# A change to a kernel

A Trainium2 kernel in raw Bass. Each change is traced through the code before it is run; then its result is given, and at the end why.

## The inputs

From the reference program:

~~~python
kernel_name = 'mk_metaformer_d2_conv_nhwc768_r4_4c4161'
~~~

The reference program's inputs, by name, type and shape:

~~~text
x: float32 [8, 16, 16, 192]
L0_conv_qkv_w: float32 [576, 192]
L0_conv_qkv_b: float32 [576]
L0_conv_proj_w: float32 [192, 192]
L0_conv_proj_b: float32 [192]
L0_conv_rel_pos_h: float32 [27, 16]
L0_conv_rel_pos_w: float32 [27, 16]
L0_ffn_in_weight: float32 [768, 192]
L0_ffn_in_bias: float32 [768]
L0_ffn_out_weight: float32 [768, 192]
L1_conv_w1: complex64 [4, 48, 48]
L1_conv_b1: complex64 [4, 48]
L1_conv_w2: complex64 [4, 48, 48]
L1_conv_b2: complex64 [4, 48]
L1_conv_Wb: float32 [192, 192]
L1_conv_bb: float32 [192]
L1_ffn_gate_w: float32 [8, 192]
L1_ffn_w1: float32 [8, 192, 768]
L1_ffn_b1: float32 [8, 768]
L1_ffn_w2: float32 [8, 768, 192]
L1_ffn_b2: float32 [8, 192]
~~~

## The kernel

This version passes the check below. Parts that the changes do not touch are left out, as marked.

~~~python
from contextlib import ExitStack
import concourse.bass as bass
from concourse import mybir
F32 = mybir.dt.float32
BF16 = mybir.dt.bfloat16
I32 = mybir.dt.int32
ALU = mybir.AluOpType
ACT = mybir.ActivationFunctionType
X = mybir.AxisListType.X
ds = bass.ds
P = 128
NIMG = 8
SIDE = 16
TOK = SIDE * SIDE
NTOK = NIMG * TOK
NT = NTOK // P
D = 192
C = 96
WS = 14
WIN = WS * WS
NH = 12
HD = 16
# ... lines 23 to 29 left out
HALF = 64
KROWS = HALF + 48
AUG = 48
HID = 768
HT = HID // P
FREQ = SIDE * (SIDE // 2 + 1)
FT = FREQ // 2
NE = 8
NTILE = 39
CAP = NTOK + P
FREE = NE * CAP
GROUPS = NT // 4
DX = D + 4
XB = 4
W1W = HT * P + HT // 2 * P + HT
BIG = -1.0e30
DOWN, UP = 122144, 181376
MAX_AHEAD = 10
# ... lines 48 to 52 left out
INVERT_AT = 2
TURN_AT = 6
PRODUCT_AT = {3: 0, 4: 1, 6: 2, 8: 3}
def metaformer(nc, a, out):
    with ExitStack() as ctx:
# ... lines 58 to 63 left out
        ps = ctx.enter_context(nc.psum_tensor("ps", [P, 8, 512], F32))
# ... lines 65 to 68 left out
        xs_d = dram("xs_d", (FREE + P, DX))
        x = sb("x", [P, NT, D])
        ident = sb("ident", [P, P])
# ... lines 72 to 111 left out
        def memory(offset, end):
            pos = [offset]
            def place(name, shape, dt=F32):
                t = nc.alloc_sbuf_tensor_at(name, shape, dt, offset=pos[0])
                size = 4
                for n in shape[1:]:
                    size *= n
                pos[0] += -(-size // 32) * 32
                assert pos[0] <= end
                return t
            return place
        w1e = sb("w1e", [P, NE, W1W])
        w2e = sb("w2e", [P, NE, HT, D])
        b2e = sb("b2e", [P, NE, D])
        up = memory(UP, 229376)
# ... lines 127 to 129 left out
        wout = up("wout", [P, HT, D])
        xt = up("xt", [C + 1, 2, 512])
        wb = up("wb", [C + 1, 2, D])
        dft = up("dft", [P, 2, 2 * FREQ])
# ... lines 134 to 138 left out
        down = memory(DOWN, UP)
        xn = down("xn", [P, 4, D])
        xf = down("xf", [C, 2, 2, 2, FREQ])
        y1 = down("y1", [C, 2, 2, 2, FREQ])
# ... lines 143 to 148 stand in the diff
        rev = down("rev", [P, 4, NE])
        step128 = down("step128", [P, NE, 40])
# ... lines 151 to 157 stand in the diff
        rstd4 = down("rstd4", [P, 4])
        g = {n: down("g_" + n, [P, 4, NE]) for n in
             ("logit", "sub", "exp", "prob", "eq", "one1", "one2", "rest", "both", "tot", "cum", "slot", "t")}
        v4 = {n: down("v_" + n, [P, 4]) for n in ("max", "sum", "rsum", "m1", "k1", "m2", "k2", "den", "rden",
                                                  "w1", "w2", "s1", "s2")}
        v8 = {n: down("e_" + n, [P, NE]) for n in ("next", "cnt", "padded", "end")}
        next_i = down("next_i", [P, NE], I32)
        above = down("above", [P, NE, 40])
        ended = down("ended", [P, 40, NE])
# ... lines 167 to 178 stand in the diff
        ys = over_ht("ys", [P, 2, D])
        yb = over_ht("yb", [P, D])
        names = ("spare_ok x_in0 x_in1 x_in2 x_in3 ident_in rel_in w1_in w2_in w3_in "
                 "stat_ok aggr_ok var_ok sd_ok rstd_ok ones_ok zero_ok "
                 "n1 t1 xt1_ok q1_ps k1_ps v1_ps q1_ok k1_ok v1_ok k1_out0 k1_out1 q1_out kp_out "
                 "rel_ps relh_ok relw_ok rel_out0 rel_out1 low_ok k1_low q1_low c_low0 c_low1 "
                 "const_in lb0 lb1 lf0 lf1 v_pair "
                 "m_ps m_red m_turned m_row_ok m_in t_ps t_exp pv o_zero o_tr o_rec o_nrm o_ok o_out o_last0 o_last1 "
# ... lines 187 to 197 stand in the diff
        def keys_stored(eng):
            for k in range(2):
                eng.wait_ge(s[f"k1_out{k}"], 1 + 16 * 4 * (NIMG // 2))
            eng.wait_ge(s["kp_out"], 64)
        def rel_copies(eng, copy, r):
            kind = r % 2
            out_ = rels[:, kind, :].rearrange("p (b t) -> p b t", b=NIMG)
            for j in range(4):
                eng.wait_ge(s["rel_ps"], 4 * r + j + 1)
                bank = ps[0:84, 4 * kind + j, :]
                if kind == 0:
                    rows = bank.rearrange("p (r x) -> p r x", r=4)
                    n = NIMG * WS
                    copy(out_[:, :, 4 * WS * j:4 * WS * (j + 1)].rearrange("p b (r w) -> p r b w", r=4),
                         rows[:, :, 0:n].rearrange("p r (b w) -> p r b w", b=NIMG), "relh_ok")
                    copy(out_[:, :, MAINC + 8 * j:MAINC + 8 * (j + 1)].rearrange("p b (r w) -> p r b w", r=4),
                         rows[:, :, n:P].rearrange("p r (b w) -> p r b w", b=NIMG), "relh_ok")
# ... lines 215 to 229 left out
        def _(sp):
            for name in from_one:
                sp.sem_inc(s[name], 1)
# ... lines 233 to 236 left out
            sp.dma_start(ident[:], a["ident"]).then_inc(s["ident_in"], 16)
# ... lines 238 to 248 left out
            sp.dma_start(xs_d[FREE:, :], a["free_rows"]).then_inc(s["free_in"], 16)
            with sp.Fori(0, NIMG // 2) as it:
                for u in range(2):
                    sp.wait_ge(s["k1_low"], 1 + 2 * it + u + 1)
                    for gq in range(2):
                        sp.dma_start(k_d[0][gq * C:(gq + 1) * C, ds(PAD0 + KBLK * u + it * (2 * KBLK), KBLK)],
                                     kst[:, u, gq, :]).then_inc(s[f"k1_out{u}"], 16)
                        sp.dma_start(k_d[1][gq * C:(gq + 1) * C, ds(PAD0 + KBLK * u + it * (2 * KBLK), KBLK)],
# ... lines 257 to 274 left out
            def load_pair(p, n, low, queries_keys=True, positions=True):
                Q, K = (qb, kb) if low else (qa, ka)
                for e in range(2):
                    r = e * HALF
                    sq = s[("lb" if low else "lf") + str(n)]
                    if queries_keys:
                        sp.dma_start(Q[r:r + HD, n, :], q_d[low][ds(HD * e + 2 * HD * p, HD), :]).then_inc(sq, 16)
                        sp.dma_start(K[r:r + HD, n, :], k_d[low][ds(HD * e + 2 * HD * p, HD), :]).then_inc(sq, 16)
                    if positions:
                        for kind in range(2):
                            sp.dma_start(Q[r + HD + WS * kind:r + HD + WS * (kind + 1), n, :],
                                         rel_d[low][kind][ds(WS * e + 2 * WS * p, WS), :]).then_inc(sq, 16)
# ... lines 287 to 304 left out
            for e in range(2):
                for kind in range(2):
                    first = e * HALF + HD + WS * kind
                    sp.dma_start(qb[first:first + WS, 0, :], lowr[WS * e:WS * e + WS, kind, :]
# ... lines 309 to 321 left out
            def store_outputs(p, to_dram):
                sp.wait_ge(s["o_ok"], 1 + 2 * p + 2)
                for par in range(2):
                    for e in range(2):
# ... lines 326 to 329 left out
                        else:
                            first = HD * e + 2 * HD * p - C
                            dst = ao[first:first + HD, 1, :]
# ... lines 333 to 347 left out
            for k in range(2):
                sp.wait_ge(s["o_ok"], 1 + 2 * (NPAIR - 1) + k + 1)
                for par in range(2):
                    for e in range(2):
                        r = HALF * par + 32 * e
                        rows = slice(C - 2 * HD + HD * e, C - HD + HD * e)
                        dst = ao[rows, 1, 4 * TOK * k:4 * TOK * (k + 1)].rearrange("p (q par t) -> p q par t", q=2, par=2)
                        sp.dma_start(dst[:, :, par, :], ot[r:r + HD, k, :].rearrange("p (q t) -> p q t", q=2)
                                     ).then_inc(s[f"o_last{k}"], 16)
            sp.wait_ge(s["o_out"], 1 + 64 * (NPAIR - 1))
# ... lines 358 to 364 stand in the diff
                sp.dma_start(w2e[:, e, :, :], a["w2e"][:, e, :, :]).then_inc(s["w3_in"], 16)
            sp.dma_start(b2e[:].rearrange("p e d -> p (e d)"), a["b2e"].broadcast_to([P, NE * D])).then_inc(s["w3_in"], 16)
            sp.wait_ge(s["res"], 1 + 3 * NT // 2)
            sp.dma_start(out[0:NT].rearrange("t p d -> p t d"), x[:]).then_inc(s["res_out"], 16)
            sp.dma_start(out[NT], a["free_rows"][:, 0:D]).then_inc(s["res_out"], 16)
            sp.wait_ge(s["g_run"], GROUPS + 1)
            for e in range(NE):
                first = sp.value_load(next_i[0:1, e:e + 1], min_val=0, max_val=FREE - P)
                sp.dma_start(xs_d[ds(first, P), :], a["free_rows"]).then_inc(s["free_in"], 16)
            def first_slot_of(j):
                return sp.value_load(tile_slot[0:1, ds(j, 1)], min_val=0, max_val=FREE)
            def load_rows(j, b, first=None):
                if first is None:
                    first = first_slot_of(j)
                sp.dma_start(xs[:, b, :], xs_d[ds(first, P), :]).then_inc(s[f"xs_in{b}"], 16)
            sp.wait_ge(s["g_tab"], 2)
            firsts = [first_slot_of(j) for j in range(XB)]
            sp.wait_ge(s["free_in"], 16 * (NE + 1))
            sp.wait_ge(s["sc"], 16 * 2 * NT)
            for j in range(XB):
                load_rows(j, j, firsts[j])
            rounds = NTILE // XB - 1
            with sp.Fori(0, rounds) as it:
                for u in range(XB):
                    sp.wait_ge(s["e_ys"], 1 + XB * it + u + 1)
                    load_rows(XB * it + XB + u, u)
            for j in range(XB * (rounds + 1), NTILE):
                sp.wait_ge(s["e_ys"], 1 + j - XB + 1)
                load_rows(j, j % XB)
        @block.gpsimd
        def _(pool):
# ... lines 396 to 412 left out
            def values(p, nbuf):
                for lo, hi, rows in ((0, 2 * NIMG, 98), (2 * NIMG, 3 * NIMG + 1, P)):
                    nc.gpsimd.tensor_copy(
                        vp[0:rows, nbuf, lo:hi, :, 0:HD],
                        v_all[0:rows, lo:hi, ds(p * 32, 32)].rearrange("p k (e d) -> p k e d", e=2)
# ... lines 418 to 441 left out
            nc.gpsimd.dma_start(ab2[:], a["ab2"].broadcast_to([FT, 4 * C])).then_inc(s["w2_in"], 16)
            pool.wait_ge(s["w2_in"], 16 * 13)
            late_op(nc.gpsimd.tensor_scalar(aw1[:, :, 2, :], aw1[:, :, 1, :], -1.0, None, ALU.mult))
            late_op(nc.gpsimd.tensor_scalar(aw2[:, :, 1, 0, :], aw2[:, :, 0, 1, :], -1.0, None, ALU.mult))
            with pool.Fori(0, NPAIR // 2 - 1) as it:
                for nbuf in range(2):
                    pool.wait_ge(s["pv"], 1 + 10 * it + 5 * nbuf + 5)
                    values(2 * it + 2 + nbuf, nbuf)
            for k in range(2):
# ... lines 451 to 476 stand in the diff
                nc.scalar.activation(dst, src, ACT.Copy).then_inc(s[done], 1)
            prepared = [0]
            def prepare(func):
# ... lines 480 to 493 left out
            def queries(i, u, first):
                act.wait_ge(s["q1_ps"], i + 1)
                copy(qt[:, :, ds(first, TOK)], ps[0:C, 2, :].rearrange("p (g t) -> p g t", g=2), "q1_ok")
            turned_image(0, 0)
            deviation(4, NT)
            with act.Fori(0, NIMG // 2 - 1) as it:
# ... lines 500 to 530 left out
            with act.Fori(0, NPAIR // 2 - 1) as it:
# ... lines 532 to 543 left out
            def gelus(it):
                for m in range(HT):
                    act.wait_ge(s["h_ps"], it * (HT // 2) + m // 2 + 1)
                    if m == 0:
                        act.wait_ge(s["f_ps"], 1 + it * 2)
                    nc.scalar.activation(ht[:, m, :], ps[:, 2 + m % 4, :], ACT.Gelu,
                                         bias=win[:, W1W - HT + m:W1W - HT + m + 1]).then_inc(s["h_ok"], 1)
            def spectrum(it, chunks=(0, 1)):
                for k in [2 * c + i for c in chunks for i in range(2)]:
                    act.wait_ge(s["a_x"], 1 + it * 4 + k + 1)
                    copy(xf[:, k // 2, k % 2, :, :].rearrange("p r f -> p (r f)"), ps[0:C, 2 + k, 0:2 * FREQ], "a_xf")
            def rectified(it):
                for k in range(4):
                    act.wait_ge(s["a_p1"], it * 4 + k + 1)
                    nc.scalar.activation(y1[:, k // 2, k % 2, :, :].rearrange("p i f -> p (i f)"),
                                         ps[0:C, 2 + k, 0:2 * FREQ], ACT.Relu,
# ... lines 560 to 570 left out
            def mixing(it):
                spectrum(it, (0,))
                root(it - 1)
                act.wait_ge(s["a_out"], 1 + it * 2)
                turned_tokens(it + GROUPS)
# ... lines 576 to 605 left out
            def gelu(j, u):
                act.wait_ge(s["e_h"], j + 1)
                for m in range(HT):
                    nc.scalar.activation(hts[:, u, m, :], ps[:, 1 + 2 * u + m % 2, m // 2 * P:(m // 2 + 1) * P],
                                         ACT.Gelu, bias=wst[:, u, W1W - HT + m:W1W - HT + m + 1]).then_inc(s["e_g"], 1)
            def turned(j):
                act.wait_ge(s["e_t"], j + 1)
# ... lines 613 to 624 left out
        def _(dve):
            def stats(t):
                nc.vector.bn_stats(stat[:, ds(t, 1), :], x[:, ds(t, 1), :]).then_inc(s["stat_ok"], 1)
# ... lines 628 to 632 left out
            def variances(n, lo, hi, eps):
# ... lines 634 to 638 left out
                nc.vector.tensor_scalar(rstd[:, lo:hi], mv[:, lo:hi, 1], eps, None, ALU.add).then_inc(s["var_ok"], 1)
# ... lines 640 to 661 left out
            def keys_values(i, u, outs, t2):
# ... lines 663 to 672 left out
                nc.vector.tensor_copy(v_all[:, ds(i + 2 * NIMG, 1), :], ps[:, 6:7, 0:D]).then_inc(s["v1_ok"], 1)
# ... lines 674 to 681 left out
            nc.vector.tensor_scalar(kpad[:], ps[0:C, 3, 0:2 * PAD0].rearrange("p (g t) -> p g t", g=2), HD ** -0.5, None,
                                    ALU.mult).then_inc(s["k1_ok"], 1)
# ... lines 684 to 715 left out
            def sums_out(p, k, step):
# ... lines 717 to 723 left out
                elif step == 2:
                    dve.wait_ge(s["o_rec"], done + 1)
                    nc.vector.tensor_tensor(by_block(onr[:])[:, :, 0:HD], by_block(ott[:])[:, :, 0:HD],
                                            rinv[:].unsqueeze(2).broadcast_to([P, 16, HD]), ALU.mult
# ... lines 728 to 733 left out
            def pair(p, n):
                first = p == 0
                for mu in range(MAX_AHEAD, 20):
                    step = mu - MAX_AHEAD - INVERT_AT
                    if 0 <= step < 4 and not first:
                        sums_out(p - 1, 1, step)
                    if p + 1 < NPAIR:
                        maxima(p + 1, 1 - n, mu)
                for mu in range(MAX_AHEAD):
                    if p + 2 < NPAIR:
                        maxima(p + 2, n, mu)
                    step = mu - MAX_AHEAD + 4
                    if step >= 0:
                        sums_out(p, 0, step)
# ... lines 748 to 756 left out
            for step in range(4):
                sums_out(NPAIR - 1, 1, step)
            def carry_wait():
                nc.vector.tensor_copy(carry4[:], ident[0:1, 0:1])
            def onto_residual(t, bank, made, group_tile=None):
                xi = x[:, ds(t, 2), :]
                nc.vector.tensor_tensor(xi, xi, ps[:, bank, 0:2 * D].rearrange("p (k d) -> p k d", k=2), ALU.add
# ... lines 764 to 767 left out
                for k in range(2):
                    if group_tile is None:
                        stats(t + k)
                    else:
                        nc.vector.bn_stats(st4[:, group_tile + k, :], x[:, ds(t + k, 1), :]).then_inc(s["n_stat"], 1)
# ... lines 773 to 791 left out
            with dve.Fori(0, GROUPS - 1) as it:
# ... lines 793 to 797 left out
            dve.wait_ge(s["t4"], 1 + GROUPS)
            normals(0)
            residual("f_ps", NT // 2, GROUPS - 1)
            variances(3, NT - 4, NT, 1e-6)
            inv_std(NT - 4, NT)
            def biases(it):
                for k in range(4):
                    dve.wait_ge(s["a_p2"], it * 4 + k + 1)
                    nc.vector.tensor_tensor(y2[:, k // 2, k % 2, :], ps[0:FT, 2 + k, 0:4 * C], ab2[:], ALU.add
                                            ).then_inc(s["a_y2"], 1)
            tt, red = nc.vector.tensor_tensor, nc.vector.tensor_reduce
# ... lines 809 to 813 left out
            def per8(v):
                return v.unsqueeze(2).broadcast_to([P, 4, NE])
# ... lines 816 to 819 left out
            def mixed(it):
                for k in range(2):
                    dve.wait_ge(s["a_out"], 1 + it * 2 + k + 1)
                    onto_residual(it * 4 + 2 * k, 6 + k, NT + it * 2 + k, 2 * k)
                dve.wait_ge(s["n_stat"], 4 * it + 4)
                carry_wait()
                for k in range(4):
# ... lines 827 to 843 stand in the diff
                link(group, red(v4["max"][:], g["logit"][:], X, ALU.max))
                link(group, tt(g["sub"][:], g["logit"][:], per8(v4["max"][:]), ALU.subtract))
                dve.wait_ge(s["g_exp"], group + 1)
                link(group, red(v4["sum"][:], g["exp"][:], X, ALU.add))
                link(group, nc.vector.reciprocal(v4["rsum"][:], v4["sum"][:]))
                link(group, tt(g["prob"][:], g["exp"][:], per8(v4["rsum"][:]), ALU.mult))
                def pick(p_, m, k_, one):
                    link(group, red(v4[m][:], g[p_][:], X, ALU.max))
                    link(group, tt(g["eq"][:], g[p_][:], per8(v4[m][:]), ALU.is_equal))
                    link(group, tt(g["t"][:], g["eq"][:], rev[:], ALU.mult))
                    link(group, red(v4[k_][:], g["t"][:], X, ALU.max))
                    link(group, tt(g[one][:], rev[:], per8(v4[k_][:]), ALU.is_equal))
                pick("prob", "m1", "k1", "one1")
                link(group, nc.vector.scalar_tensor_tensor(g["rest"][:], g["one1"][:], -2.0, g["prob"][:],
                                                           ALU.mult, ALU.add))
                pick("rest", "m2", "k2", "one2")
                tt(g["both"][:], g["one1"][:], g["one2"][:], ALU.add).then_inc(s["g_both"], 1)
                link(group, tt(v4["den"][:], v4["m1"][:], v4["m2"][:], ALU.add))
                link(group, nc.vector.tensor_scalar(v4["den"][:], v4["den"][:], 1e-9, None, ALU.add))
# ... lines 863 to 872 stand in the diff
                link(group, nc.vector.tensor_tensor_scan(flat(g["cum"]), scan0[:].rearrange("p e t -> p (e t)"),
                                                         flat(g["tot"]), 0.0, ALU.mult, ALU.add))
                link(group, tt(flat(g["t"]), flat(g["cum"]), flat(g["tot"]), ALU.subtract))
                link(group, tt(g["slot"][:], by_expert(g["t"]).rearrange("p e t -> p t e"),
                               v8["next"][:].unsqueeze(1).broadcast_to([P, 4, NE]), ALU.add))
                link(group, tt(g["slot"][:], g["slot"][:],
                               ps[:, 1, 0:4 * NE].rearrange("p (t e) -> p t e", e=NE), ALU.add))
# ... lines 880 to 886 stand in the diff
                token_rows(it - 1)
                if more:
                    dve.wait_ge(s["a_x"], 1 + it * 4 + 4)
                    normals(it + 1)
                choices(it - 1)
                biases(it)
# ... lines 893 to 910 stand in the diff
                ins.then_inc(s["tchain"], 1)
                dve.wait_ge(s["tchain"], steps[0])
            dve.wait_ge(s["g_run"], GROUPS)
            nc.vector.tensor_copy(next_i[:], v8["next"][:]).then_inc(s["g_run"], 1)
            step(tt(v8["cnt"][:], v8["next"][:], first_slot[:], ALU.subtract))
            step(tt(above[:], v8["cnt"][:].unsqueeze(2).broadcast_to([P, NE, 40]), step128[:], ALU.is_gt))
            step(red(v8["padded"][:], above[:], X, ALU.add))
            step(nc.vector.tensor_scalar(v8["padded"][:], v8["padded"][:], float(P), None, ALU.mult))
            step(nc.vector.tensor_tensor_scan(v8["end"][:], ones[:, 0:NE], v8["padded"][:], 0.0, ALU.mult, ALU.add))
            ends = v8["end"][:].unsqueeze(1).broadcast_to([P, 40, NE])
            step(tt(ended[:], ends, step128[:].rearrange("p e j -> p j e"), ALU.is_le))
            step(red(tile["ended"][:], ended[:], X, ALU.add))
            step(nc.vector.tensor_scalar(tile["expert"][:], tile["ended"][:], float(NE - 1), None, ALU.min))
            nc.vector.tensor_copy(texp_i[:], tile["expert"][:]).then_inc(s["g_tab"], 1)
            step(tt(ended[:], ended[:], ends, ALU.mult))
            step(red(tile["begin"][:], ended[:], X, ALU.max))
            step(tt(tile["inside"][:], step128[:, 0, :], tile["begin"][:], ALU.subtract))
            step(nc.vector.tensor_scalar(tile["used"][:], tile["ended"][:], float(NE), None, ALU.is_lt))
            step(tt(tile["inside"][:], tile["inside"][:], tile["used"][:], ALU.mult))
            step(nc.vector.scalar_tensor_tensor(tile["slot"][:], tile["ended"][:], float(CAP), tile["inside"][:],
# ... lines 931 to 936 stand in the diff
                e = dve.value_load(texp_i[0:1, ds(j, 1)], min_val=0, max_val=NE - 1)
                if gelus is not None:
                    dve.wait_ge(s["e_g"], gelus)
                nc.vector.tensor_copy(wst[:, u, :], w1e[:, ds(e, 1), :].rearrange("p o w -> p (o w)")
                                      ).then_inc(s["e_wc"], 1)
            def result(j, b, u, adds):
                e = dve.value_load(texp_i[0:1, ds(j, 1)], min_val=0, max_val=NE - 1)
                dve.wait_ge(s["e_y"], j + 1)
# ... lines 945 to 951 stand in the diff
                dve.wait_ge(s["e_wd"], j + 1)
                tt(wrow[:, 1:2], wrow[:, 0:1], xs[:, b, D + 1:D + 2], ALU.add).then_inc(s["e_w"], 1)
                dve.wait_ge(s["e_w"], j + 1)
                nc.vector.tensor_scalar(ys[:, u, :], yb[:], wrow[:, 1:2], None, ALU.mult).then_inc(s["e_ys"], 1)
            for j in range(2):
# ... lines 957 to 971 stand in the diff
            def two(dst, lhs, rhs):
                mm(dst, lhs(0)[0:C], rhs(0)[0:C], start=True, stop=False)
                return mm(dst, lhs(1), rhs(1), start=False, stop=True)
            pe.wait_ge(s["ident_in"], 16)
            pe.wait_ge(s["zero_ok"], 4)
            def turn_image(i, u, first=False):
                pe.wait_ge(s["n1"], 2 * i + 2)
                if not first:
                    pe.wait_ge(s["xt1_ok"], i)
                for k in range(2):
                    for c in range(2):
                        last = nc.tensor.transpose(ps[0:C, u, c * TOK + k * P:c * TOK + (k + 1) * P],
                                                   xn1[:, u, k, c * C:(c + 1) * C], ident[:])
# ... lines 985 to 1004 left out
            turn_image(0, 0, first=True)
            pe.wait_ge(s["w1_in"], 32)
            with pe.Fori(0, NIMG // 2 - 1) as it:
# ... lines 1008 to 1024 left out
            def relative(r):
                gq, kind = r // 2, r % 2
                qi = qt[:, gq, :].rearrange("p (b t) -> p b t", b=NIMG)
                for j in range(4):
# ... lines 1029 to 1031 left out
                    for q in range(4):
# ... lines 1033 to 1039 left out
                        elif i < WS:
# ... lines 1041 to 1071 left out
            def max_turn(p, n):
# ... lines 1073 to 1077 left out
                nc.tensor.transpose(ps[0:8, MAX_BANKS[2], 2 * P:3 * P], nege[:, n, :], ident[:]).then_inc(s["m_turned"], 1)
# ... lines 1079 to 1132 left out
            def pair(p, n):
                first = p == 0
                for j in range(10):
# ... lines 1136 to 1143 left out
                    if j == 0:
                        if not first:
# ... lines 1146 to 1172 left out
            def project(i, bank):
                for k in range(2):
                    last = two(ps[:, bank, k * D:(k + 1) * D], lambda c: ao[:, c, ds(i * TOK + k * P, P)],
                               lambda c: wproj[:, c, :])
                last.then_inc(s["p_ps"], 1)
            def turn(src):
                for c in range(2):
                    for k in range(4):
                        last = nc.tensor.transpose(ps[0:C, c, k * P:(k + 1) * P], src[:, k, c * C:(c + 1) * C], ident[:])
# ... lines 1182 to 1195 left out
            def turn_hidden(src):
                for c in range(2):
                    for k in range(4):
                        last = nc.tensor.transpose(ps[:, c, k * P:(k + 1) * P], src[:, k, 64 * c:64 * c + P], ident[:])
                last.then_inc(s["t4"], 1)
            def hidden_layer(it):
                pe.wait_ge(s["xt4_ok"], it * 2 + 2)
                for i in range(HT // 2):
                    if i == 2:
                        pe.wait_ge(s["h_ok"], it * HT + 2)
                    banks = [2 + (2 * i + q) % 4 for q in range(2)]
                    for q in range(2):
                        m = 2 * i + q
                        mm(ps[:, banks[q], :], win[:, m * P:(m + 1) * P], xh[:, 1 - q, :], start=True, stop=False)
                    for q in range(2):
                        half = (HT + i) * P
# ... lines 1212 to 1222 stand in the diff
            tokens_normal(0)
            turn_hidden(xn)
# ... lines 1225 to 1239 stand in the diff
                    c, i = k // 2, k % 2
                    for q in range(2):
                        last = mm(ps[0:C, 2 + k, 0:2 * FREQ], xn[:, 2 * i + q, c * C:(c + 1) * C], dft[:, q, :],
                                  start=(q == 0), stop=(q == 1))
                    last.then_inc(s["a_x"], 1)
            def mix(k):
                for c in range(2):
                    rows = C + c
                    mm(ps[:, 6 + k // 2, (k % 2) * D:(k % 2 + 1) * D], xt[0:rows, c, k * P:(k + 1) * P],
                       wb[0:rows, c, :], start=(c == 0), stop=False)
            def first_layer(it, c):
                for part in range(2):
# ... lines 1252 to 1254 left out
                    dst = ps[0:C, 2 + k, 0:2 * FREQ]
                    mm(dst, aw1[:, c, part, :], xf[:, c, :, 0, :], start=True, stop=False)
                    mm(dst, aw1[:, c, (2, 0)[part], :], xf[:, c, :, 1, :], start=False, stop=True).then_inc(s["a_p1"], 1)
            def second_layer(it):
                pe.wait_ge(s["xt4_ok"], 2 * GROUPS + it * 2 + 2)
# ... lines 1260 to 1270 left out
            def inverse(it, i):
                for k in (2 * i, 2 * i + 1):
                    q = k % 2
                    if q == 0:
                        pe.wait_ge(s["a_y2"], 1 + it * 4 + 2 * i + 2)
                    else:
                        mix(k)
                    for f in range(2):
                        for r in range(2):
                            last = mm(ps[:, 6 + i, q * D:(q + 1) * D], idft[:, f, r, q * P:(q + 1) * P],
                                      y2[:, i, f, :].rearrange("p (c r d) -> p c r d", c=2, r=2)[:, :, r, :],
# ... lines 1282 to 1292 stand in the diff
                for k in range(4):
                    for c in range(2):
                        last = mm(ps[:, 0, k * NE:(k + 1) * NE], xtm[:, c, k * P:(k + 1) * P], gate[:, c, :],
                                  start=(c == 0), stop=(c == 1))
# ... lines 1297 to 1302 left out
            def mixing(it, more):
                forward(it)
                first_layer(it, 0)
                pe.wait_ge(s["xt4_ok"], 2 * GROUPS + it * 2 + 2)
                turn_rows(it - 1)
# ... lines 1308 to 1311 left out
                inverse(it, 0)
                if more:
                    tokens_normal(GROUPS + 1 + it)
                    pe.wait_ge(s["g_slot"], 2 * it)
# ... lines 1316 to 1322 stand in the diff
            first_layer(0, 1)
            second_layer(0)
            inverse(0, 0)
# ... lines 1326 to 1335 stand in the diff
            pe.wait_ge(s["w3_in"], 16 * (2 * NE + 1))
            def turn_x(j, u, loaded):
                pe.wait_ge(s[f"xs_in{u}"], loaded)
                pe.wait_ge(s["e_xt"], j)
                for c in range(2):
                    last = nc.tensor.transpose(ps[:, 0, c * P:(c + 1) * P], xs[:, u, 64 * c:64 * c + P], ident[:])
                last.then_inc(s["e_t"], 1)
            def first(j, u, gelus):
                pe.wait_ge(s["e_wc"], j + 1)
                pe.wait_ge(s["e_xt"], j + 1)
                if gelus is not None:
                    pe.wait_ge(s["e_g"], gelus)
                def hidden(m):
                    return ps[:, 1 + 2 * u + m % 2, m // 2 * P:(m // 2 + 1) * P]
                for m in range(HT):
                    mm(hidden(m), wst[:, u, m * P:(m + 1) * P], xst[:, 1 - m % 2, :], start=(m < 2), stop=False,
                       skip_group_check=True)
                for m in range(HT):
                    r = slice(64 * (m % 2), 64 * (m % 2) + 64)
                    half = (HT + m // 2) * P
                    last = mm(hidden(m), wst[r, u, half:half + P], xst[r, m % 2, :], start=False, stop=True,
                              skip_group_check=True)
                last.then_inc(s["e_h"], 1)
            def second(j, u):
                e = pe.value_load(texp_i[0:1, ds(j, 1)], min_val=0, max_val=NE - 1)
                pe.wait_ge(s["e_g"], HT * (j + 1))
                pe.wait_ge(s["e_ys"], 1 + j)
                for k in range(HT):
                    last = mm(ps[:, 5, 0:D], hts[:, u, k, :], w2e[:, ds(e, 1), k, :], start=(k == 0), stop=(k == HT - 1))
                last.then_inc(s["e_y"], 1)
            turn_x(0, 0, 16)
            first(0, 0, None)
            turn_x(1, 1, 16)
            first(1, 1, None)
            turn_x(2, 2, 16)
            second(0, 0)
            with pe.Fori(0, (NTILE - 3) // XB) as it:
                for u in range(XB):
                    j = XB * it + u + 2
                    first(j, u % 2, HT * (XB * it + u + 1))
                    turn_x(XB * it + u + 3, (u + 3) % XB, it * 16 + 16 * (1 + (u + 3) // XB))
                    second(XB * it + u + 1, (u + 1) % 2)
            first(NTILE - 1, (NTILE - 1) % 2, HT * (NTILE - 2))
            second(NTILE - 2, (NTILE - 2) % 2)
            second(NTILE - 1, (NTILE - 1) % 2)
def constants():
# ... lines 1382 to 1409 left out
    spec = np.fft.rfftn(eye, axes=(1, 2), norm="ortho").reshape(TOK, FREQ)
    dft = np.concatenate([spec.real, spec.imag], 1)[order].astype(np.float32)
    fe = np.eye(FREQ).reshape(FREQ, SIDE, SIDE // 2 + 1)
    inv = [np.fft.irfftn(fe * z, s=(SIDE, SIDE), axes=(1, 2), norm="ortho").reshape(FREQ, TOK)[:, order]
# ... lines 1414 to 1416 left out
    scan0 = np.ones((P, NE, 4), np.float32)
    scan0[:, :, 0] = 0
    free_rows = np.zeros((P, DX), np.float32)
    free_rows[:, D] = NTOK + np.arange(P)
    return {
        "ident": np.eye(P, dtype=np.float32),
        "kconst": kconst, "qconst": qconst,
        "dft": dft.reshape(2, P, 2 * FREQ).transpose(1, 0, 2),
        "idft": idft.reshape(2, FT, 2, TOK).transpose(1, 0, 2, 3),
        "tri": np.triu(np.ones((P, P), np.float32), 1),
        "rev": np.broadcast_to(np.arange(NE, 0, -1, dtype=np.float32), (P, 4, NE)),
        "step128": np.broadcast_to(P * j, (P, NE, 40)),
        "first_slot": np.broadcast_to(CAP * np.arange(NE, dtype=np.float32), (P, NE)),
# ... lines 1430 to 1435 stand in the diff
    grid = np.arange(TOK).reshape(SIDE, SIDE)
    return np.concatenate([grid[:, :WS].reshape(-1), grid[:, WS:].reshape(-1)])
def chunked(w, bias=None):
# ... lines 1439 to 1445 left out
def packed(w, b):
    import numpy as np
    cols = w.reshape(D, HT, P)
    full = [cols[64:, m] if m % 2 == 0 else cols[:P, m] for m in range(HT)]
    half = [np.concatenate([cols[:64, m], cols[P:, m + 1]]) for m in range(0, HT, 2)]
    return np.concatenate(full + half + [b.reshape(HT, P).T], 1)
# ... lines 1452 to 1458 left out
def layout(v):
# ... lines 1460 to 1469 left out
    arr["wout"] = v["L0_ffn_out_weight"].reshape(HT, P, D).transpose(1, 0, 2)
# ... lines 1471 to 1473 left out
    w1, w2 = parts(np.ascontiguousarray(v["L1_conv_w1"])), parts(np.ascontiguousarray(v["L1_conv_w2"]))
    arr["aw1"], arr["aw2"] = (
        np.stack([np.stack([diagonal(w[2 * c:2 * c + 2, :, :, r]) for r in range(2)], 1) for c in range(2)], 1)
        for w in (w1, w2))
# ... lines 1478 to 1482 left out
    arr["w2e"] = v["L1_ffn_w2"].reshape(NE, HT, P, D).transpose(2, 0, 1, 3)
# ... lines 1484 to 1499 left out
~~~

## The check

Each version is built for the chip and then run in the instruction-level simulator with its race detector on. The run must end, and the outputs must be finite and agree with the reference within bounds. A version can fail by a data race, a semaphore race, a deadlock, NaN or inf, wrong values, a read of memory that it has not written, or a refusal by the build. The simulator fills memory that was never written with NaN and refuses most reads of bytes that still belong to an earlier tile.

## Change 1, to the kernel above

~~~diff
--- before.py
+++ after.py
@@ -143,6 +143,9 @@
         y2 = down("y2", [FT, 2, 2, 4 * C])
         ht = down("ht", [P, HT, 512])
         xh = down("xh", [P, 2, 512])
+        xh_at = DOWN + 4 * (4 * D + 2 * 4 * 2 * FREQ + 2 * 4 * 2 * FREQ + 16 * C + HT * 512)
+        over_xh = memory(xh_at, xh_at + 4 * 2 * 512)
+        ht_end = memory(xh_at - 2 * 4 * 4 * DX, xh_at)
         gate = down("gate", [C, 2, NE])
         tri = down("tri", [P, P])
         ones = down("ones", [P, P])
@@ -151,7 +154,7 @@
         scan0 = down("scan0", [P, NE, 4])
         first_slot = down("first_slot", [P, NE])
         places = down("places", [P, NT])
-        slot_i = [down(f"slot_i{k}", [P, 2, 4], I32) for k in range(2)]
+        slot_i = [down(f"slot_i{k}", [P, 2, 4], I32) for k in range(GROUPS)]
         place_i = down("place_i", [P, 2], I32)
         st4 = down("st4", [P, 4, 6])
         mv4 = down("mv4", [P, 4, 2])
@@ -167,12 +170,16 @@
         tile = {n: down("tile_" + n, [P, 40]) for n in ("ended", "begin", "used", "inside", "slot", "expert", "rev")}
         tile_slot = down("tile_slot_i", [P, 40], I32)
         texp_i = down("texp_i", [P, 40], I32)
+        adds = down("adds", [P, 40])
+        add_base = down("add_base", [P, 40])
+        add_wait = down("add_wait_i", [P, 40], I32)
         wrow = down("wrow", [P, 2])
-        rows = [down(f"rows{k}", [P, 4, DX]) for k in range(2)]
+        rows3 = down("rows3", [P, 4, DX])
         carry4 = down("carry4", [1, 1])
         xtm = down("xtm", [C, 2, 512])
         xst = down("xst", [P, 2, P])
-        over_ht = memory(DOWN + 4 * 4 * D, DOWN + 4 * (4 * D + 2 * 4 * 2 * FREQ + 2 * 4 * 2 * FREQ + 16 * C + HT * 512))
+        rows = [over_xh("rows0", [P, 4, DX])] + [ht_end(f"rows{k}", [P, 4, DX]) for k in (1, 2)] + [rows3]
+        over_ht = memory(DOWN + 4 * 4 * D, xh_at - 2 * 4 * 4 * DX)
         xs = over_ht("xs", [P, XB, DX])
         wst = over_ht("wst", [P, 2, W1W])
         hts = over_ht("hts", [P, 2, HT, P])
@@ -187,11 +194,11 @@
                  "ao_in p_ps res n4 t4 xt4_ok h_ps h_ok f_ps "
                  "a_x a_xf a_p1 a_y1 a_p2 a_y2 a_out moe_in xz "
                  "n_stat n_aggr n_var n_sd n_inv g_n g_t g_xt g_ps gchain g_exp g_both g_col g_rank g_run g_slot g_tab sc "
-                 "scattered tchain free_in res_out "
-                 "xs_in0 xs_in1 xs_in2 xs_in3 e_t e_xt e_wc e_h e_g e_y e_yb e_place e_wd e_w e_ys added")
+                 "tchain free_in res_out "
+                 "xs_in0 xs_in1 xs_in2 xs_in3 e_t e_xt e_wc e_h e_g e_y e_yb e_place e_wd e_w e_ys added0 added1")
         s = {n: sem(n) for n in names.split()}
         from_one = ("xt1_ok q1_ok k1_ok k1_low v1_ok t1 k1_out0 k1_out1 o_ok t_exp pv o_out res t4 f_ps "
-                    "a_x a_y2 a_out scattered e_ys").split()
+                    "a_x a_y2 a_out e_ys").split()
         block = ctx.enter_context(nc.Block())
         def rel_done(eng, r):
             eng.wait_ge(s[("relh_ok", "relw_ok")[r % 2]], (8, 5)[r % 2] * (r // 2 + 1))
@@ -358,7 +365,7 @@
             for k in range(2):
                 sp.wait_ge(s[f"o_last{k}"], 64)
             for dst, name in ((gate, "gate"), (tri, "tri"), (rev, "rev"), (step128, "step128"),
-                              (scan0, "scan0"), (first_slot, "first_slot"), (places, "places")):
+                              (scan0, "scan0"), (first_slot, "first_slot"), (places, "places"), (add_base, "add_base")):
                 sp.dma_start(dst[:], a[name]).then_inc(s["moe_in"], 16)
             for e in range(NE):
                 sp.dma_start(w1e[:, e, :], a["w1e"][:, e, :]).then_inc(s["w3_in"], 16)
@@ -451,26 +458,32 @@
                 pool.wait_ge(s[f"o_last{k}"], 64)
             nc.gpsimd.memset(ones[:], 1.0).then_inc(s["xz"], 1)
             for group in range(GROUPS):
-                last = group == GROUPS - 1
                 pool.wait_ge(s["g_slot"], 2 * group + 2)
                 pool.wait_ge(s["g_col"], 4 * group + 4)
                 for t in range(4):
                     for k in range(2):
                         nc.gpsimd.indirect_dma_start(
-                            xs_d[:, :], bass.IndirectOffsetOnAxis(ap=slot_i[last][:, k, t:t + 1], axis=0),
-                            rows[last][:, t, :], None).then_inc(s["sc"], 16)
-                pool.wait_ge(s["sc"], 128 * (group + 1))
-                pool.sem_inc(s["scattered"], 1)
+                            xs_d[:, :], bass.IndirectOffsetOnAxis(ap=slot_i[group][:, k, t:t + 1], axis=0),
+                            rows[group][:, t, :], None).then_inc(s["sc"], 16)
+            pool.wait_ge(s["g_tab"], 3)
             pool.wait_ge(s["res_out"], 32)
             acc = out.rearrange("t p d -> (t p) d")
             for j in range(NTILE):
+                u = j % 2
+                if j >= 2:
+                    pool.wait_ge(s[f"added{u}"], 16 * (j // 2))
+                if j >= 3:
+                    first = pool.value_load(add_wait[0:1, j:j + 1], min_val=16, max_val=16 * NTILE)
                 pool.wait_ge(s["e_ys"], 1 + j + 1)
-                if j:
-                    pool.wait_ge(s["added"], 16 * j)
+                if j >= 3:
+                    pool.wait_ge(s[f"added{1 - u}"], first)
+                elif j:
+                    pool.wait_ge(s[f"added{1 - u}"], 16)
                 nc.gpsimd.indirect_dma_start(
                     acc, bass.IndirectOffsetOnAxis(ap=place_i[:, j % 2:j % 2 + 1], axis=0), ys[:, j % 2, :], None,
-                    compute_op=ALU.add).then_inc(s["added"], 16)
-            pool.wait_ge(s["added"], 16 * NTILE)
+                    compute_op=ALU.add).then_inc(s[f"added{u}"], 16)
+            for u in range(2):
+                pool.wait_ge(s[f"added{u}"], 16 * ((NTILE + 1 - u) // 2))
         @block.scalar
         def _(act):
             def copy(dst, src, done):
@@ -827,17 +840,15 @@
                     nc.vector.bn_aggr(mv4[:, k, :], st4[:, k, :]).then_inc(s["n_aggr"], 1)
                 dve.wait_ge(s["n_aggr"], 4 * it + 4)
                 nc.vector.tensor_scalar(rstd4[:], mv4[:, :, 1], 1e-5, None, ALU.add).then_inc(s["n_var"], 1)
-            def token_rows(group, last=False):
+            def token_rows(group):
                 dve.wait_ge(s["n_sd"], group + 1)
                 nc.vector.reciprocal(rstd4[:], rstd4[:]).then_inc(s["n_inv"], 1)
-                if not last:
-                    dve.wait_ge(s["scattered"], 1 + group)
                 dve.wait_ge(s["n_inv"], group + 1)
                 for k in range(4):
-                    nc.vector.tensor_scalar(rows[last][:, k:k + 1, 0:D], x[:, ds(group * 4 + k, 1), :], mv4[:, k, 0:1],
+                    nc.vector.tensor_scalar(rows[group][:, k:k + 1, 0:D], x[:, ds(group * 4 + k, 1), :], mv4[:, k, 0:1],
                                             rstd4[:, k:k + 1], ALU.subtract, ALU.mult).then_inc(s["g_n"], 1)
-                nc.vector.tensor_copy(rows[last][:, :, D], places[:, ds(group * 4, 4)]).then_inc(s["g_col"], 1)
-            def choices(group, last=False):
+                nc.vector.tensor_copy(rows[group][:, :, D], places[:, ds(group * 4, 4)]).then_inc(s["g_col"], 1)
+            def choices(group):
                 chain[0] = 0
                 dve.wait_ge(s["g_ps"], group + 1)
                 link(group, nc.vector.tensor_copy(flat(g["logit"]), ps[:, 0, 0:4 * NE]))
@@ -863,10 +874,10 @@
                 link(group, nc.vector.reciprocal(v4["rden"][:], v4["den"][:]))
                 link(group, tt(v4["w1"][:], v4["m1"][:], v4["rden"][:], ALU.mult))
                 link(group, tt(v4["w2"][:], v4["m2"][:], v4["rden"][:], ALU.mult))
-                nc.vector.tensor_copy(rows[last][:, :, D + 1], v4["w2"][:]).then_inc(s["g_col"], 1)
-                tt(rows[last][:, :, D + 2], v4["w1"][:], v4["w2"][:], ALU.subtract).then_inc(s["g_col"], 1)
-                nc.vector.tensor_copy(rows[last][:, :, D + 3], v4["k1"][:]).then_inc(s["g_col"], 1)
-            def slots(group, last=False):
+                nc.vector.tensor_copy(rows[group][:, :, D + 1], v4["w2"][:]).then_inc(s["g_col"], 1)
+                tt(rows[group][:, :, D + 2], v4["w1"][:], v4["w2"][:], ALU.subtract).then_inc(s["g_col"], 1)
+                nc.vector.tensor_copy(rows[group][:, :, D + 3], v4["k1"][:]).then_inc(s["g_col"], 1)
+            def slots(group):
                 dve.wait_ge(s["g_rank"], 2 * group + 2)
                 link(group, nc.vector.tensor_copy(by_expert(g["tot"]),
                                                   ps[:, 1, 4 * NE:8 * NE].rearrange("p (t e) -> p e t", e=NE)))
@@ -880,7 +891,7 @@
                 for k, one in enumerate(("one1", "one2")):
                     link(group, tt(g["t"][:], g["slot"][:], g[one][:], ALU.mult))
                     link(group, red(v4[f"s{k + 1}"][:], g["t"][:], X, ALU.add))
-                    nc.vector.tensor_copy(slot_i[last][:, k, :], v4[f"s{k + 1}"][:]).then_inc(s["g_slot"], 1)
+                    nc.vector.tensor_copy(slot_i[group][:, k, :], v4[f"s{k + 1}"][:]).then_inc(s["g_slot"], 1)
                 tt(v8["next"][:], v8["next"][:], by_expert(g["cum"])[:, :, 3], ALU.add).then_inc(s["g_run"], 1)
                 assert chain[0] == LINKS
             def mixing(it, more):
@@ -893,18 +904,18 @@
                 slots(it - 1)
                 mixed(it)
             dve.wait_ge(s["w2_in"], 16 * 13)
-            dve.wait_ge(s["moe_in"], 16 * 7)
+            dve.wait_ge(s["moe_in"], 16 * 8)
             nc.vector.tensor_copy(v8["next"][:], first_slot[:])
             dve.wait_ge(s["a_x"], 1 + 4)
             normals(1)
             biases(0)
             mixed(0)
-            with dve.Fori(1, GROUPS - 1) as it:
+            for it in range(1, GROUPS - 1):
                 mixing(it, True)
             mixing(GROUPS - 1, False)
-            token_rows(GROUPS - 1, True)
-            choices(GROUPS - 1, True)
-            slots(GROUPS - 1, True)
+            token_rows(GROUPS - 1)
+            choices(GROUPS - 1)
+            slots(GROUPS - 1)
             steps = [0]
             def step(ins):
                 steps[0] += 1
@@ -931,6 +942,9 @@
                                                 ALU.mult, ALU.add))
             nc.vector.tensor_copy(tile_slot[:], tile["slot"][:]).then_inc(s["g_tab"], 1)
             step(nc.vector.tensor_scalar(tile["rev"][:], tile["expert"][:], -1.0, float(NE), ALU.mult, ALU.add))
+            step(tt(adds[:, 1:40], tile["expert"][:, 1:40], tile["expert"][:, 0:39], ALU.not_equal))
+            step(nc.vector.scalar_tensor_tensor(adds[:, 1:40], adds[:, 1:40], 16.0, add_base[:, 1:40], ALU.mult, ALU.add))
+            nc.vector.tensor_copy(add_wait[:, 1:40], adds[:, 1:40]).then_inc(s["g_tab"], 1)
             dve.wait_ge(s["g_tab"], 2)
             dve.wait_ge(s["w3_in"], 16 * (2 * NE + 1))
             def weights(j, u, gelus):
@@ -945,7 +959,7 @@
                 nc.vector.tensor_tensor(yb[:], ps[:, 5, 0:D], b2e[:, ds(e, 1), :].rearrange("p o d -> p (o d)"),
                                         ALU.add).then_inc(s["e_yb"], 1)
                 if adds is not None:
-                    dve.wait_ge(s["added"], 16 * adds)
+                    dve.wait_ge(s[f"added{u}"], adds)
                 nc.vector.tensor_copy(place_i[:, u:u + 1], xs[:, b, D:D + 1]).then_inc(s["e_place"], 1)
                 nc.vector.scalar_tensor_tensor(wrow[:, 0:1], xs[:, b, D + 3:D + 4], tile["rev"][:, ds(j, 1)],
                                                xs[:, b, D + 2:D + 3], ALU.is_equal, ALU.mult).then_inc(s["e_wd"], 1)
@@ -957,15 +971,15 @@
                 weights(j, j, None)
             for j in range(XB):
                 weights(j + 2, j % 2, HT * (j + 1))
-                result(j, j, j % 2, j - 1 if j >= 2 else None)
+                result(j, j, j % 2, 16 * (j // 2) if j >= 2 else None)
             with dve.Fori(1, NTILE // XB) as it:
                 for u in range(XB):
                     weights(XB * it + u + 2, u % 2, HT * (XB * it + u + 1))
-                    result(XB * it + u, u, u % 2, XB * it + u - 1)
+                    result(XB * it + u, u, u % 2, (16 * XB // 2) * it + 16 * (u // 2))
             for j in range(XB * (NTILE // XB), NTILE):
                 if j + 2 < NTILE:
                     weights(j + 2, j % 2, HT * (j + 1))
-                result(j, j % XB, j % 2, j - 1)
+                result(j, j % XB, j % 2, 16 * (j // 2))
         @block.tensor
         def _(pe):
             mm = nc.tensor.matmul
@@ -1212,11 +1226,12 @@
                         r = slice(64 * q, 64 * q + 64)
                         last = mm(ps[:, banks[q], :], win[r, half:half + P], xh[r, q, :], start=False, stop=True)
                     last.then_inc(s["h_ps"], 1)
-                pe.wait_ge(s["h_ok"], it * HT + HT)
                 pe.wait_ge(s["res"], 1 + NT // 2 + it * 2)
-            def output_layer(half):
+            def output_layer(it, half):
                 for k in (2 * half, 2 * half + 1):
                     for m in range(HT):
+                        if k == 0:
+                            pe.wait_ge(s["h_ok"], it * HT + m + 1)
                         last = mm(ps[:, 6 + half, (k % 2) * D:(k % 2 + 1) * D], ht[:, m, k * P:(k + 1) * P],
                                   wout[:, m, :], start=(m == 0), stop=(m == HT - 1))
                 last.then_inc(s["f_ps"], 1)
@@ -1225,15 +1240,15 @@
             pe.wait_ge(s["res"], 1 + NT // 2)
             for it in range(GROUPS - 1):
                 hidden_layer(it)
-                output_layer(0)
+                output_layer(it, 0)
                 tokens_normal(it + 1)
                 turn_hidden(xn)
-                output_layer(1)
+                output_layer(it, 1)
             hidden_layer(GROUPS - 1)
-            output_layer(0)
+            output_layer(GROUPS - 1, 0)
             tokens_normal(GROUPS)
             turn(xn)
-            output_layer(1)
+            output_layer(GROUPS - 1, 1)
             def forward(it):
                 pe.wait_ge(s["a_y2"], 1 + it * 4)
                 for k in range(4):
@@ -1282,11 +1297,11 @@
                                       start=False, stop=(f == 1 and r == 1))
                     if q == 1:
                         last.then_inc(s["a_out"], 1)
-            def turn_rows(group, own=False):
+            def turn_rows(group):
                 pe.wait_ge(s["g_n"], 4 * group + 4)
                 for c in range(2):
                     for k in range(4):
-                        last = nc.tensor.transpose(ps[0:C, c, k * P:(k + 1) * P], rows[own][:, k, c * C:(c + 1) * C], ident[:])
+                        last = nc.tensor.transpose(ps[0:C, c, k * P:(k + 1) * P], rows[group][:, k, c * C:(c + 1) * C], ident[:])
                 last.then_inc(s["g_t"], 1)
             def gates(group):
                 pe.wait_ge(s["g_xt"], 2 * group + 2)
@@ -1316,7 +1331,7 @@
                     turn(xn)
                 inverse(it, 1)
             pe.wait_ge(s["h_ok"], GROUPS * HT)
-            pe.wait_ge(s["moe_in"], 16 * 7)
+            pe.wait_ge(s["moe_in"], 16 * 8)
             pe.wait_ge(s["xz"], 1)
             forward(0)
             first_layer(0, 0)
@@ -1326,10 +1341,10 @@
             tokens_normal(GROUPS + 1)
             turn(xn)
             inverse(0, 1)
-            with pe.Fori(1, GROUPS - 1) as it:
+            for it in range(1, GROUPS - 1):
                 mixing(it, True)
             mixing(GROUPS - 1, False)
-            turn_rows(GROUPS - 1, True)
+            turn_rows(GROUPS - 1)
             gates(GROUPS - 1)
             ranks(GROUPS - 1)
             pe.wait_ge(s["g_tab"], 1)
@@ -1430,6 +1445,7 @@
         "scan0": scan0,
         "places": np.arange(NTOK, dtype=np.float32).reshape(NT, P).T,
         "free_rows": free_rows,
+        "add_base": np.broadcast_to(16 * ((np.maximum(j, 1) - 1) // 2), (P, 40)),
     }
 def window_order():
     import numpy as np
~~~

### Trace

1. The diff, hunk by hunk.
- Places: adds `xh_at`, `over_xh`, `ht_end`, all raw offsets inside the DOWN region.
- `slot_i` grows from 2 to GROUPS = 4 tensors.
- Adds `adds`, `add_base`, `add_wait`. The two `rows` become four: `rows0` from `over_xh`, `rows1` and `rows2` from `ht_end`, and `rows3`. The end bound of `over_ht` moves.
- Semaphores: `scattered` and `added` go; `added0` and `added1` come.
- SP: one more `moe_in` load, so 8.
- Pool: scatters without the drain per group; the adds wait on two semaphores and a loaded register.
- DVE: `rows[group]`, `slot_i[group]`, unrolled loop, an `add_wait` chain, waits on `added{u}`.
- PE: `h_ok` waits move into `output_layer`; `rows[group]`; unrolled loop.
- constants: `add_base`.

2. Sizes of the DOWN region, in bytes relative to DOWN. FREQ = 16*9 = 144, D = 192, C = 96, HT = 6.
- `xn` [P,4,192]: 3072, so 0..3072.
- `xf` [C,2,2,2,144]: 8*144*4 = 4608, so 3072..7680.
- `y1`, the same: 7680..12288.
- `y2` [FT,2,2,384]: 6144, so 12288..18432.
- `ht` [P,6,512]: 12288, so 18432..30720.
- `xh` [P,2,512]: 4096, so 30720..34816.

All are multiples of 32, so `place` adds no padding. Line numbers show nothing hidden between `xn` (140) and `ones` (148).

3. Does `xh_at` equal 30720? The expression is 4*(768 + 2*4*2*144 + 2*4*2*144 + 1536 + 3072) = 4*(768 + 2304 + 2304 + 1536 + 3072) = 4*9984 = 39936. The terms for `xf` and `y1` are 16*FREQ each, while the tensors hold 8*FREQ each. It overshoots by 9216 bytes. In the old code this number was only the end bound of `over_ht`. Its contents are 3136 + 9280 + 6144 + 1536 + 768 = 20864 from 3072, ending at 23936, so the loose bound never placed anything. Now it places tensors.

4. Where do the new rows land? Each is 4*196*4 = 3136 bytes. `rows1` starts at 39936 - 6272 = 33664 and ends at 36800; `rows2` is 36800..39936; `rows0` is 39936..43072. The asserts hold (3136 <= 4096, 6272 exactly). Overlapping placements are not refused, since `over_ht` already relies on them.

5. Who else owns those bytes? After `xh`: `gate` 34816..34880, `tri` ..35392, `ones` ..35904, `rev` ..36032, `step128` ..37312, `scan0` ..37440, `first_slot` ..37472, `places` ..37536, four `slot_i` ..37664, `place_i` ..37696, `st4` ..37792, `mv4` ..37824, `rstd4` ..37856, 13 `g` tensors of 128 ..39520, 13 `v4` of 32 ..39936. Then `v8` with `next` at 39936..39968, `cnt`, `padded`, `end` ..40064, `next_i` ..40096, `above` ..41376, `ended` ..42656, and the tile tensors from there. Thus `rows0` begins exactly on `v8["next"]`, `rows1` covers `gate`, `tri`, `ones`, `rev` and part of `step128`, and `rows2` covers the rest with `g` and `v4`.

6. First use, group 0. DVE runs `tensor_copy(v8["next"][:], first_slot[:])`, then `mixed(0)`, then `mixing(1, True)`, whose `token_rows(0)` writes `rows[0][:, 0:1, 0:D]` at 39936..40704. `next` now holds eight normalised token values in place of 0, CAP, 2*CAP and so on. `slots(0)` adds this `next` into `g["slot"]`, so slot numbers for all experts sit near zero and some may round below zero. Wrong values are certain from here unless something stops the run first.

7. Is there also an unordered pair in group 0? In `slots(0)` the second `slot_i[0]` copy brings `g_slot` to 2. The next DVE instruction is `tt(v8["next"][:], v8["next"][:], ..., ALU.add)`, writing 39936..39968 and incrementing `g_run`. Pool waits `g_slot` >= 2 and `g_col` >= 4, then issues the scatter whose source is `rows[0][:, 0, :]`, 39936..40720. Pool does not wait on `g_run`, and DVE does not wait on `sc`; the removed `scattered` was the only wait of that kind. The DMA read and DVE write of the same 32 bytes per partition have no order. This holds on every schedule.

8. Is an earlier race present? `turn_rows(0)` reads `rows[0]` on PE, and DVE writes `next` only after `g_ps` and `g_rank`, which follow those transposes. `xh` shares bytes only with `rows1`, written at `token_rows(1)` after the feed-forward phase. The `moe_in` loads are awaited by 16*8 on DVE and PE. None precedes step 7.

9. Group 1 adds more. `token_rows(1)` overwrites `tri` and `gate`, later read by PE for group 1, and `rev`, read by DVE in `pick`. For group 2, `token_rows(2)` writes over `places` before copying from it, and over `g` and `v4`, which the chain of group 3 then rewrites with no wait for the scatter of `rows[2]`.

10. Remaining places. Adds: j = 2 waits `added0` >= 16 and `added1` >= 16. j = 3 has u = 1, waits `added1` >= 16, then `added0` >= 16, or 32 if the expert changed; j = 0 and 2 give exactly 32. j = 38 waits `added0` >= 304 (19 adds), and `added1` base is 16*18 = 288, plus 16 gives 304, which j = 37 reaches. The DVE form 32*it + 16*(u//2) equals 16*(j//2). The final waits are 320 and 304, matching 20 and 19 adds. `add_wait` is read after `g_tab` >= 3, and its writer is the third `g_tab` increment.

11. PE `output_layer`: k = 0 waits `h_ok` for m+1, and half 1 follows after all six. The hidden layer's other waits remain, and these `h_ok` waits cover the reads of `ht`.

12. Space: the region ends at `xst`, 52896, below UP - DOWN = 59232. No build refusal there.

13. Weighing. The offset fault is certain. Its first consequences come in group 0: corrupted `next`, then an unordered DVE write against the scatter's read of `rows[0]`. With the race detector on, the race should be reported before any output comparison. A rival is an out-of-range scatter index derived from the corrupted `next`, possible but data-dependent; wrong values rank behind both. Forecast: a data race on the bytes shared by `rows0` and `v8["next"]`.

Verdict before the run: it fails with a data race (chance of passing: 3 in 100).

### Result

The version read memory that it had not written, or went out of bounds.

~~~text
RuntimeError: Attempt to read data for sbuf tensor e_next_109 (id: 105) accessed memory that's potentially conflicting with
  - rows0_133 (line 115, 
~~~

## Trying a fix

Steps 3 to 6 found this fault: `e_next_109` is `v8["next"]` at DOWN + 39936, exactly where `rows0_133` starts, and line 115 is the allocation inside `place`. The repair must count 8*FREQ elements each for `xf` and `y1`, so that `xh_at` is DOWN + 30720.

~~~diff
--- before.py
+++ after.py
@@ -144,5 +144,5 @@
         ht = down("ht", [P, HT, 512])
         xh = down("xh", [P, 2, 512])
-        xh_at = DOWN + 4 * (4 * D + 2 * 4 * 2 * FREQ + 2 * 4 * 2 * FREQ + 16 * C + HT * 512)
+        xh_at = DOWN + 4 * (4 * D + 2 * 4 * FREQ + 2 * 4 * FREQ + 16 * C + HT * 512)
         over_xh = memory(xh_at, xh_at + 4 * 2 * 512)
         ht_end = memory(xh_at - 2 * 4 * 4 * DX, xh_at)
~~~

`rows0` now takes 30720 to 33856 inside `xh`, and `rows1` and `rows2` take 24448 to 30720, the end of `ht`; both tensors are idle by then. `over_ht` ends at 23936, under its bound of 24448. The remaining risk is in the now overlapping adds: unused tiles share the free rows of `out[NT]` and one expert number, so neighbouring adds there may be reported as a race. Chance of passing: 70 in 100.

The patched version failed with a data race.

~~~text
RaceCondition: Single-core race (core 0)
READ(out) without proper synchronization with prior op WRITE(out) that updates added0 to 304, but this READ only waited on added0 >= 288. Both are SDMA packets (numbered per (queue, engine) ring, over the whole run, in the order their producers registered them): prior is packet #81 on SWDGE queue 0 (qPoolDynamic) engine 11; current is packet #82 on SWDGE queue 0 (qPoolDynamic) engine 0: different SDMA engines of one queue, and nothing but a waited semaphore orders packets across engines. Remedy: wait the earlier DMA's semaphore before issuing the later one, or keep every packet of one destinat [cut]
[cut]
~~~

### A second try, on top of the first

The overlap is gone and a fault it hid shows. 304 on `added0` is its nineteenth add, j = 36; the READ belongs to j = 37, whose `add_wait` is 16 * (36 // 2) = 288 when its expert equals tile 36's. The change skips the last add on equal experts. That is sound for used tiles: all but an expert's last are full, so tokens differ. An unused tile has `tile["ended"]` = NE, but `ALU.min` gives it expert NE - 1; its slot is FREE, where `free_rows` names places NTOK to NTOK + 127. Another unused tile, or a partly filled last tile of expert 7, adds to those rows too, on any engine. The repair must add 16 for every unused tile. Doing so in `adds` keeps the overlap of used tiles.

~~~diff
--- before.py
+++ after.py
@@ -944,4 +944,6 @@
             step(nc.vector.tensor_scalar(tile["rev"][:], tile["expert"][:], -1.0, float(NE), ALU.mult, ALU.add))
             step(tt(adds[:, 1:40], tile["expert"][:, 1:40], tile["expert"][:, 0:39], ALU.not_equal))
+            step(nc.vector.scalar_tensor_tensor(adds[:, 1:40], tile["ended"][:, 1:40], float(NE - 1), adds[:, 1:40],
+                                                ALU.is_gt, ALU.max))
             step(nc.vector.scalar_tensor_tensor(adds[:, 1:40], adds[:, 1:40], 16.0, add_base[:, 1:40], ALU.mult, ALU.add))
             nc.vector.tensor_copy(add_wait[:, 1:40], adds[:, 1:40]).then_inc(s["g_tab"], 1)
~~~

An unused tile now yields 1 before the factor 16, so j = 37 waits `added0` >= 304, which add 36 reaches, and j = 38 waits `added1` >= 304, the count after j = 37. The maximum keeps the flag at 0 or 1, so no wait exceeds its supply. `step` counts the new link itself. The race report came only at tile 37, which suggests that earlier pairs of one expert are accepted; a later hidden fault is the remaining risk. Chance of passing: 88 in 100.

The patched version passed the check.

The runs confirm both repairs in turn: the first patch removed the refused read, and the second let the check pass, though no chip ran it. It cures both faults. Pairs of unused tiles lose their overlap. "for every unused tile" is one tile too wide where expert 7's last tile is full: the first unused tile then shares no row with it and waits without need. No other printed place needs mending.

## Why change 1 failed

The first fault is a bound that became a placement. Before the change the expression only closed `over_ht`, whose tensors end well below it, and both `rows` came from `down`, on bytes of their own. The rule that stopped the run is the check's: it refuses a read of bytes now held under another tensor's name. By the code a chip would be harmed too, because `next` would hold token values when the slots are computed.

The second fault is one of order. An accumulate reads its destination and writes it later, and the Trainium skill's DMA page says that another accumulate on the same bytes must wait for the earlier one's semaphore. As the message puts it, nothing but a waited semaphore orders packets across engines. Before the change `pool.wait_ge(s["added"], 16 * j)` made each add wait for all earlier ones, so shared free rows did no harm.

The trace in hindsight. Steps 3 to 5 are right, and their offsets recount correctly. Step 6 has the fatal read in hand ("`slots(0)` adds this `next` into `g["slot"]`") but files it only as wrong values. The stated check refuses reads of bytes that another tensor holds. That read stands in `slots(0)` before the `slot_i` copies that raise `g_slot` to 2, so it comes before the scatter of step 7 can be issued. The unordered pair of step 7 is real by the printed waits, but later. Step 13 ranked the race first without the refusal among the rivals.

Step 10 recounted semaphore values but never asked which DRAM rows two adds share. `tile["expert"]` is `ended` clipped to `NE - 1`, so `not_equal` gives 0 from expert 7's last tile into the unused ones. The patched version raises that flag wherever `ended` is above `NE - 1`. The run with the offset alone mended shows that this race was real and hidden behind the first fault.

To carry over. When a hand-written offset stops being a loose end bound and starts placing tensors, recompute it from the tensor shapes. Then find, for each overlapped name, the first read that follows a write under the other name with no write under its own name in between, because the check refuses most such reads, and does so before any later race. When a wait between accumulates is thinned out, list the rows that each pair can share, padding rows included.
